# A change to a kernel

A Trainium2 kernel in Tile for eight cores. Each change is traced through the code before it is run; then its result is given, and at the end why.

## The inputs

From the reference program:

~~~python
kernel_name = 'mk_flamingo_gated_d1_seqx_r2_091c78'
~~~

The reference program's inputs, by name, type and shape, before any split over the cores:

~~~text
x: bfloat16 [16, 256, 512]
ctx_1024: bfloat16 [16, 256, 512]
g_xattn: bfloat16 [1]
g_ffn: bfloat16 [1]
L0_xattn_Wq: bfloat16 [512, 512]
L0_xattn_Wk: bfloat16 [512, 512]
L0_xattn_Wv: bfloat16 [512, 512]
L0_xattn_Wo: bfloat16 [512, 512]
L0_xattn_bo: bfloat16 [512]
L0_ffn_router_w: bfloat16 [512, 8]
L0_ffn_w_gate: bfloat16 [8, 512, 256]
L0_ffn_w_up: bfloat16 [8, 512, 256]
L0_ffn_w_down: bfloat16 [8, 256, 512]
L0_ffn_ws_gate: bfloat16 [512, 512]
L0_ffn_ws_up: bfloat16 [512, 512]
L0_ffn_ws_down: bfloat16 [512, 512]
~~~

## The kernel

This version passes the check below.

~~~python
from concourse import mybir, bass
from concourse.libnrt import PhysicalAddress, get_dma_mask_from_physical, logical_to_physical_core_id
from concourse.masks import make_identity
BF = mybir.dt.bfloat16
F32 = mybir.dt.float32
AF = mybir.ActivationFunctionType
ALU = mybir.AluOpType
AX = mybir.AxisListType
SCALE = float(1.0 / (32.0 ** 0.5))
NEG = -1.0e30
def input_shard_spec():
    cores = ("core_a", "core_b", "hbm")
    return {"x": (cores, None, None), "ctx_1024": (cores, None, None)}
def kernel(tc, ins, outs):
    nc = tc.nc
    x, ctx, out = ins["x"], ins["ctx_1024"], outs[0]
    from contextlib import ExitStack
    with ExitStack() as st:
        sb = st.enter_context(tc.sbuf_pool(name="sb", bufs=1))
        wk = st.enter_context(tc.sbuf_pool(name="wk", bufs=2))
        ps = st.enter_context(tc.psum_pool(name="ps", bufs=1))
        def bank(dtype=F32, shape=None, tag="m", bufs=2, name="m"):
            return ps.tile(shape or [128, 512], dtype, tag=tag, bufs=bufs, name=name)
        every = []
        PE = mybir.EngineType.PE
        warm = sb.tile([128, 512], BF, name="warm")
        nc.vector.memset(warm[:], 0.0)
        half = sb.tile([128, 4], F32, name="half")
        nc.vector.memset(half[:], -0.5)
        tdum = sb.tile([128, 1], F32, name="tdum")
        nc.scalar.activation(out=tdum[:], in_=half[:, 0:1], func=AF.Exp)
        ident = sb.tile([128, 128], BF, name="ident")
        make_identity(nc, ident[:])
        maskU = sb.tile([128, 2, 128], BF, name="maskU")
        nc.gpsimd.memset(maskU[:], 0.0)
        nc.gpsimd.affine_select(
            out=maskU[:], in_=maskU[:], pattern=[[0, 2], [-1, 128]], compare_op=ALU.is_ge,
            fill=NEG, base=0, channel_multiplier=1,
        )
        xs = sb.tile([128, 4, 512], BF, name="xs")
        cT = [sb.tile([128, 4, 256], BF, name=f"cT{b}") for b in range(2)]
        xv = x.rearrange("b (t p) d -> p (b t) d", p=128)
        wkq = sb.tile([128, 8, 512], BF, name="wkq", tag="big0")
        wvo = sb.tile([128, 8, 512], BF, name="wvo", tag="big1")
        wT = {"k": wkq[:, 0:4, :], "q": wkq[:, 4:8, :], "v": wvo[:, 0:4, :], "o": wvo[:, 4:8, :]}
        wraw = {"q": sb.tile([128, 4, 512], BF, name="wraw", tag="cw0")[:]}
        gx = sb.tile([128, 2], BF, name="gx")
        bo = sb.tile([128, 512], BF, name="bo")
        rw = sb.tile([128, 4, 8], BF, name="rw")
        wsg = sb.tile([128, 4, 512], BF, name="wsg")
        wsu = sb.tile([128, 4, 512], BF, name="wsu")
        wsd = sb.tile([128, 4, 512], BF, name="wsd")
        cflat = ctx.rearrange("b t d -> (b t) d")
        qv = ins["L0_xattn_Wq"].rearrange("(a p) d -> p a d", p=128)
        nc.sync.dma_start(out=xs[:, 0, :], in_=xv[:, 0, :])
        nc.scalar.dma_start(out=xs[:, 1, :], in_=xv[:, 1, :])
        nc.sync.dma_start_transpose(out=wT["k"][:, :, 0:256], in_=ins["L0_xattn_Wk"][0:256, :])
        nc.sync.dma_start_transpose(out=cT[0][:], in_=cflat[0:256, :])
        nc.scalar.dma_start(out=wraw["q"][:, 0:2, :], in_=qv[:, 0:2, :])
        nc.sync.dma_start_transpose(out=wT["k"][:, :, 256:512], in_=ins["L0_xattn_Wk"][256:512, :])
        nc.scalar.dma_start(out=wraw["q"][:, 2:4, :], in_=qv[:, 2:4, :])
        nc.sync.dma_start_transpose(out=wT["v"], in_=ins["L0_xattn_Wv"][:, :])
        nc.scalar.dma_start(out=xs[:, 2:4, :], in_=xv[:, 2:4, :])
        nc.sync.dma_start_transpose(out=cT[1][:], in_=cflat[256:512, :])
        nc.sync.dma_start_transpose(out=wT["o"], in_=ins["L0_xattn_Wo"][:, :])
        nc.gpsimd.dma_start(out=gx[:, 0:1], in_=ins["g_xattn"].rearrange("(a o) -> a o", a=1).broadcast_to([128, 1]))
        nc.gpsimd.dma_start(out=gx[:, 1:2], in_=ins["g_ffn"].rearrange("(a o) -> a o", a=1).broadcast_to([128, 1]))
        nc.gpsimd.dma_start(out=rw[:], in_=ins["L0_ffn_router_w"].rearrange("(a p) e -> p a e", p=128))
        nc.gpsimd.dma_start(out=bo[:], in_=ins["L0_xattn_bo"].rearrange("(a o) -> a o", a=1).broadcast_to([128, 512]))
        nc.sync.dma_start(out=wsg[:], in_=ins["L0_ffn_ws_gate"].rearrange("(a p) f -> p a f", p=128))
        nc.sync.dma_start(out=wsu[:], in_=ins["L0_ffn_ws_up"].rearrange("(a p) f -> p a f", p=128))
        wg, wu, wd = [], [], []
        for e in range(8):
            g = sb.tile([128, 4, 256], BF, name=f"wg{e}")
            u = sb.tile([128, 4, 256], BF, name=f"wu{e}")
            wg.append(g)
            wu.append(u)
        def load_gu():
            for e in range(8):
                nc.sync.dma_start(out=wg[e][:], in_=ins["L0_ffn_w_gate"][e].rearrange("(a p) f -> p a f", p=128))
                yield 1
                nc.sync.dma_start(out=wu[e][:], in_=ins["L0_ffn_w_up"][e].rearrange("(a p) f -> p a f", p=128))
                yield 1
        gu_loads = load_gu()
        for _ in range(4):
            next(gu_loads)
        for e in range(0, 8, 2):
            wd.append(sb.tile([128, 2, 2, 512], BF, name=f"wd{e}"))
        def load_down():
            nc.gpsimd.dma_start(out=wsd[:], in_=ins["L0_ffn_ws_down"].rearrange("(a p) f -> p a f", p=128))
            for e2 in range(4):
                nc.gpsimd.dma_start(
                    out=wd[e2][:], in_=ins["L0_ffn_w_down"][2 * e2 : 2 * e2 + 2].rearrange("e (a p) d -> p e a d", p=128)
                )
        def evac(out_ap, in_ap, eng):
            if eng == "a":
                nc.scalar.copy(out=out_ap, in_=in_ap)
            else:
                nc.vector.tensor_copy(out=out_ap, in_=in_ap)
        def ln_stats(src, nt, name):
            mv = sb.tile([128, nt, 2], F32, name=f"mv{name}")
            for t in range(nt):
                bs = wk.tile([128, 6], F32, name="bs")
                nc.vector.bn_stats(out=bs[:], in_=src[:, t, :])
                nc.vector.bn_aggr(out=mv[:, t, :], in_=bs[:])
            rs = sb.tile([128, nt], F32, name=f"rs{name}")
            nc.vector.tensor_scalar(out=rs[:], in0=mv[:, :, 1], scalar1=1e-5, scalar2=None, op0=ALU.add)
            nc.gpsimd.tensor_tensor(out=rs[:], in0=rs[:], in1=half[:, 0:nt], op=ALU.pow)
            return mv, rs
        def ln_norm(src, nt, st_, dst):
            mv, rs = st_
            for t in range(nt):
                nc.vector.tensor_scalar(
                    out=dst[:, t, :], in0=src[:, t, :], scalar1=mv[:, t, 0:1], scalar2=rs[:, t : t + 1],
                    op0=ALU.subtract, op1=ALU.mult,
                )
        def transpose_tok(src, dst, eng, tag="m"):
            pt = bank(BF, [128, 4, 256], tag=tag)
            for kd in range(4):
                for t in range(2):
                    nc.tensor.transpose(pt[:, kd, t * 128 : (t + 1) * 128], src[:, t, kd * 128 : (kd + 1) * 128], ident[:])
            for q in range(2):
                evac(dst[q] if isinstance(dst[q], bass.AP) else dst[q][:], pt[:, 2 * q : 2 * q + 2, :], eng[q])
        def transpose_w(n, half_, tag, eng):
            pt = bank(BF, [128, 4, 256], tag=tag)
            for kd in range(4):
                for o in range(2):
                    nc.tensor.transpose(
                        pt[:, kd, o * 128 : (o + 1) * 128], wraw[n][:, 2 * half_ + o, kd * 128 : (kd + 1) * 128], ident[:]
                    )
            dst = wT[n][:, :, half_ * 256 : (half_ + 1) * 256]
            if eng == "b":
                evac(dst[:, 0:2, :], pt[:, 0:2, :], "v")
                evac(dst[:, 2:4, :], pt[:, 2:4, :], "a")
            else:
                evac(dst, pt[:], eng)
            yield 530
        xT = [[sb.tile([128, 2, 256], BF, name=f"xT{b}_{q}") for q in range(2)] for b in range(2)]
        heads = {}
        vA = [sb.tile([128, 2, 16, 33], BF, name=f"vA{b}") for b in range(2)]
        xn = sb.tile([128, 4, 512], BF, name="xn", tag="cw1")
        for b in range(2):
            nc.gpsimd.memset(vA[b][:, :, :, 32:33], 1.0)
        def proj_T(n, b, hp, eng, tag="m", split=False):
            n_og = 1 if split else 2
            for g0 in range(2 * hp, 2 * hp + 2, n_og):
                p = bank(F32, [128, n_og, 256], tag=tag)
                dst = sb.tile([128, n_og, 256], BF, name=f"{n}T{b}_{g0}")
                for o2 in range(n_og):
                    og = g0 + o2
                    for kd in range(4):
                        nc.tensor.matmul(
                            p[:, o2, :], lhsT=wT[n][:, kd, og * 128 : (og + 1) * 128],
                            rhs=cT[b][:, kd, :] if n == "k" else xT[b][kd // 2][:, kd % 2, :],
                            start=(kd == 0), stop=(kd == 3),
                        )
                    heads[n, b, og] = dst[:, o2, :]
                    if o2 < n_og - 1:
                        yield 525
                if n == "k":
                    evac(dst[:], p[:], eng)
                elif eng == "a":
                    nc.scalar.mul(out=dst[:], in_=p[:], mul=SCALE)
                else:
                    nc.vector.tensor_scalar(out=dst[:], in0=p[:], scalar1=SCALE, scalar2=None, op0=ALU.mult)
                yield 525
        def proj_v(b, t, eng, tag="m", h0=0, nh=16):
            p = bank(F32, [128, nh * 32], tag=tag)
            for kd in range(4):
                nc.tensor.matmul(
                    p[:], lhsT=cT[b][:, kd, t * 128 : (t + 1) * 128], rhs=wT["v"][:, kd, h0 * 32 : (h0 + nh) * 32],
                    start=(kd == 0), stop=(kd == 3),
                )
                if kd == 1:
                    yield 33 * nh
            evac(vA[b][:, t, h0 : h0 + nh, 0:32], p[:].rearrange("p (h d) -> p h d", h=nh), eng)
            yield 33 * nh
        def run(g):
            for _ in g:
                pass
        ysb = [sb.tile([128, 2, 512], BF, name=f"ysb{b}") for b in range(2)]
        def att_S(u):
            b, og, hf = u["id"]
            rs = (2 * hf, 2 * hf + 1)
            S = ps.tile([128, 2, 512], F32, tag="s", bufs=2, name="s")
            for i, r in enumerate(rs):
                nc.tensor.matmul(
                    S[:, i, :].rearrange("p (a k) -> p a k", a=4)[:, 0:3:2, :], lhsT=ident[:], rhs=maskU[:],
                    start=True, stop=False, skip_group_check=True,
                )
            for i, r in enumerate(rs):
                sl = slice(32 * r, 32 * r + 32)
                nc.tensor.matmul(
                    S[:, i, 0:128], lhsT=heads["q", b, og][sl, 0:128], rhs=heads["k", b, og][sl, 0:128],
                    start=False, stop=True, tile_position=(32 * r, 0), skip_group_check=True,
                )
            for i, r in enumerate(rs):
                sl = slice(32 * r, 32 * r + 32)
                nc.tensor.matmul(
                    S[:, i, 128:384], lhsT=heads["q", b, og][sl, 128:256], rhs=heads["k", b, og][sl, 0:256],
                    start=False, stop=True, tile_position=(32 * r, 0), skip_group_check=True,
                )
            m0 = wk.tile([128, 2], F32, name="m0", bufs=3)
            m1 = wk.tile([128, 2], F32, name="m1", bufs=3)
            nc.vector.tensor_reduce(out=m0[:], in_=S[:, :, 0:128], axis=AX.X, op=ALU.max, negate=True)
            nc.vector.tensor_reduce(out=m1[:], in_=S[:, :, 128:384], axis=AX.X, op=ALU.max, negate=True)
            E_ = wk.tile([128, 2, 384], BF, name="E_", bufs=4)
            for i in range(2):
                nc.scalar.activation(out=E_[:, i, 0:128], in_=S[:, i, 0:128], func=AF.Exp, bias=m0[:, i : i + 1])
            for i in range(2):
                nc.scalar.activation(out=E_[:, i, 128:384], in_=S[:, i, 128:384], func=AF.Exp, bias=m1[:, i : i + 1])
            u["E"] = E_
        def att_T(u, eng):
            u["P"] = wk.tile([128, 2, 384], BF, name="P", bufs=4)
            if eng == "dma":
                nc.sync.dma_start_transpose(
                    out=u["P"][:].rearrange("p h (c q) -> p (h c) q", c=3), in_=u["E"][:].rearrange("p h k -> p (h k)")
                )
                return
            pp = bank(BF, [128, 2, 384], tag="a")
            for i in range(2):
                for k3 in range(3):
                    nc.tensor.transpose(pp[:, i, k3 * 128 : (k3 + 1) * 128], u["E"][:, i, k3 * 128 : (k3 + 1) * 128], ident[:])
            evac(u["P"][:], pp[:], eng)
        def att_V(u):
            b, og, hf = u["id"]
            P = u["P"]
            Y = bank(F32, [128, 2, 2, 33], tag="a")
            for i in range(2):
                h = og * 4 + 2 * hf + i
                nc.tensor.matmul(Y[:, 0, i, :], lhsT=P[:, i, 0:128], rhs=vA[b][:, 0, h, :], start=True, stop=True)
                nc.tensor.matmul(Y[:, 1, i, :], lhsT=P[:, i, 128:256], rhs=vA[b][:, 0, h, :], start=True, stop=False)
                nc.tensor.matmul(Y[:, 1, i, :], lhsT=P[:, i, 256:384], rhs=vA[b][:, 1, h, :], start=False, stop=True)
            rc = wk.tile([128, 2, 2, 1], F32, name="rc", bufs=3)
            nc.vector.reciprocal(out=rc[:], in_=Y[:, :, :, 32:33])
            nc.vector.tensor_tensor(
                out=ysb[b][:, :, (og * 4 + 2 * hf) * 32 : (og * 4 + 2 * hf + 2) * 32].rearrange("p a (h d) -> p a h d", h=2),
                in0=Y[:, :, :, 0:32], in1=rc[:].broadcast_to([128, 2, 2, 32]), op=ALU.mult,
            )
        tg = sb.tile([128, 2], F32, name="tg")
        xb = sb.tile([128, 4, 512], F32, name="xb", tag="big2")
        tgbo = sb.tile([128, 512], F32, name="tgbo")
        yT = [sb.tile([128, 4, 256], BF, name=f"yT{b}") for b in range(2)]
        x2 = [sb.tile([128, 2, 512], F32, name=f"x2_{b}") for b in range(2)]
        x2n = [sb.tile([128, 2, 512], BF, name=f"x2n{b}") for b in range(2)]
        x2T = [sb.tile([128, 4, 256], BF, name=f"x2T{b}") for b in range(2)]
        wbc = [None, None]
        def post_steps(b):
            keep = {}
            def flip(src, dst):
                if b == 0:
                    transpose_tok(src, [dst[:, 0:2, :], dst[:, 2:4, :]], "aa" if dst is yT[b] else "vv", tag="m")
                else:
                    for t in range(2):
                        nc.sync.dma_start_transpose(out=dst[:, :, t * 128 : (t + 1) * 128], in_=src[:, t, :])
            def s0():
                flip(ysb[b], yT[b])
            def s1(t):
                p = bank(tag="ma"[b])
                for kd in range(4):
                    nc.tensor.matmul(
                        p[:], lhsT=yT[b][:, kd, t * 128 : (t + 1) * 128], rhs=wT["o"][:, kd, :],
                        start=(kd == 0), stop=(kd == 3),
                    )
                nc.vector.scalar_tensor_tensor(
                    out=x2[b][:, t, :], in0=p[:], scalar=tg[:, 0:1], in1=xb[:, 2 * b + t, :], op0=ALU.mult, op1=ALU.add
                )
                if t == 1:
                    keep["ln"] = ln_stats(x2[b], 2, f"f{b}")
            def s1b():
                ln_norm(x2[b], 2, keep["ln"], x2n[b])
            def s2():
                flip(x2n[b], x2T[b])
            wts = sb.tile([128, 2, 8], BF, name=f"wts{b}")
            def s3():
                lp = bank(F32, [128, 2, 8], tag="a")
                for t in range(2):
                    for kd in range(4):
                        nc.tensor.matmul(
                            lp[:, t, :], lhsT=x2T[b][:, kd, t * 128 : (t + 1) * 128], rhs=rw[:, kd, :],
                            start=(kd == 0), stop=(kd == 3),
                        )
                lg = sb.tile([128, 2, 8], F32, name=f"lg{b}")
                nc.vector.tensor_copy(out=lg[:], in_=lp[:])
                srt = sb.tile([128, 2, 8], F32, name=f"srt{b}")
                ew = sb.tile([128, 2, 8], F32, name=f"ew{b}")
                sm = sb.tile([128, 2], F32, name=f"sm{b}")
                for t in range(2):
                    nc.vector.max(out=srt[:, t, :], in_=lg[:, t, :])
                nm = sb.tile([128, 2], F32, name=f"nm{b}")
                nc.vector.tensor_scalar(out=nm[:], in0=srt[:, :, 0], scalar1=-1.0, scalar2=None, op0=ALU.mult)
                for t in range(2):
                    nc.scalar.activation(
                        out=ew[:, t, :], in_=lg[:, t, :], func=AF.Exp, bias=nm[:, t : t + 1], accum_out=sm[:, t : t + 1]
                    )
                keep.update(lg=lg, srt=srt, ew=ew, sm=sm)
            def s3b():
                lg, srt, ew, sm = keep["lg"], keep["srt"], keep["ew"], keep["sm"]
                rsm = sb.tile([128, 2], F32, name=f"rsm{b}")
                nc.vector.reciprocal(out=rsm[:], in_=sm[:])
                for t in range(2):
                    nc.vector.scalar_tensor_tensor(
                        out=ew[:, t, :], in0=lg[:, t, :], scalar=srt[:, t, 5:6], in1=ew[:, t, :], op0=ALU.is_ge, op1=ALU.mult
                    )
                    nc.vector.tensor_scalar(
                        out=wts[:, t, :], in0=ew[:, t, :], scalar1=rsm[:, t : t + 1], scalar2=None, op0=ALU.mult
                    )
                wbc[b] = sb.tile([128, 8, 256], BF, name=f"wbc{b}", tag=f"cw{b}")
            def s4(ep):
                p = bank(F32, [128, 2, 256], tag="a")
                for e2 in range(2):
                    for t in range(2):
                        nc.tensor.matmul(
                            p[:, e2, t * 128 : (t + 1) * 128],
                            lhsT=wts[:, t, ep * 2 + e2 : ep * 2 + e2 + 1].broadcast_to([128, 128]), rhs=ident[:],
                            start=True, stop=True,
                        )
                evac(wbc[b][:, ep * 2 : ep * 2 + 2, :], p[:], "va"[ep % 2])
            return s0, s1, s1b, s2, s3, s3b, s4
        hs = [sb.tile([128, 20, 256], BF, name=f"hs{b}", tag=f"big{3 + b}") for b in range(2)]
        def glu(b, k, tanh, own, pool_scale):
            wg_, wu_, f0, dst, e = (wsg, wsu, 256 * k, 2 * k, None) if k < 2 else (wg[k - 2], wu[k - 2], 0, 2 * k, k - 2)
            if own:
                g = bank(F32, [128, 2, 256])[:]
                u = bank(F32, [128, 2, 256])[:]
            else:
                gu = ps.tile([128, 2, 2, 256], F32, tag="s", bufs=2, name="s")
                g, u = gu[:, 0], gu[:, 1]
            def mm(w_, o, ft):
                fs = slice(f0 + ft * 128, f0 + (ft + 1) * 128)
                for kd in range(4):
                    nc.tensor.matmul(o[:, ft, :], lhsT=w_[:, kd, fs], rhs=x2T[b][:, kd, :], start=(kd == 0), stop=(kd == 3))
            s = wk.tile([128, 2, 256], BF, name="s_act", bufs=3)
            def act():
                if tanh:
                    th = wk.tile([128, 2, 256], F32, name="th", bufs=2)
                    nc.scalar.activation(out=th[:], in_=g, func=AF.Tanh, scale=0.5)
                    return th
                nc.scalar.activation(out=s[:], in_=g, func=AF.Silu)
            mm(wg_, g, 0)
            yield 525
            mm(wg_, g, 1)
            if own:
                th = act()
            yield 525
            mm(wu_, u, 0)
            yield 525
            mm(wu_, u, 1)
            if not own:
                th = act()
            if tanh:
                nc.vector.scalar_tensor_tensor(out=s[:], in0=th[:], scalar=1.0, in1=g, op0=ALU.add, op1=ALU.mult)
            sc = 0.5
            h = hs[b][:, dst : dst + 2, :] if e is None else wk.tile([128, 2, 256], BF, name="h", bufs=3)[:]
            if tanh:
                nc.vector.scalar_tensor_tensor(out=h, in0=u, scalar=sc, in1=s[:], op0=ALU.mult, op1=ALU.mult)
            else:
                nc.vector.tensor_tensor(out=h, in0=u, in1=s[:], op=ALU.mult)
            if e is not None:
                for ft in range(2):
                    (nc.gpsimd if pool_scale else nc.vector).tensor_tensor(
                        out=hs[b][:, dst + ft, :], in0=h[:, ft, :], in1=wbc[b][:, e, :], op=ALU.mult
                    )
            yield 525
        oc = [sb.tile([128, 512 if i < 3 else 256], BF, name=f"oc{i}") for i in range(5)]
        every.extend(sb.tile([128, 7, 512], BF, name=f"ev{c}", tag=f"big{c}") for c in range(3))
        PIECES = ((0, 0, 0, 512), (0, 1, 0, 512), (1, 0, 0, 512), (1, 1, 0, 256), (1, 1, 256, 256))
        def down(k):
            b, t, c0, n = PIECES[k]
            p = bank(F32, [128, n])
            ts_ = slice(t * 128, (t + 1) * 128)
            for j in range(20):
                rhs = wsd[:, j, c0 : c0 + n] if j < 4 else wd[(j - 4) // 4][:, (j - 4) // 2 % 2, (j - 4) % 2, c0 : c0 + n]
                nc.tensor.matmul(p[:], lhsT=hs[b][:, j, ts_], rhs=rhs, start=(j == 0), stop=(j == 19))
                if j % 2 == 1 and j < 19:
                    yield n
            nc.vector.scalar_tensor_tensor(
                out=oc[k][:], in0=p[:], scalar=tg[:, 1:2], in1=x2[b][:, t, c0 : c0 + n], op0=ALU.mult, op1=ALU.add
            )
            yield n
        def chain(*gs):
            for g in gs:
                yield from g
        def call(f, *a):
            f(*a)
            yield 500
        def pump(g, ns):
            while ns > 0:
                got = next(g, None)
                if got is None:
                    return
                ns -= got
        ET = mybir.EngineType
        mctx = tc.manual_schedule(engines={ET.PE, ET.DVE, ET.Activation, ET.Pool})
        mctx.__enter__()
        def heat(n):
            wps = bank(tag="a")
            for _ in range(n):
                nc.tensor.matmul(wps[:], lhsT=warm[:, 0:128], rhs=warm[:], start=True, stop=True)
        heat(10)
        ln0 = ln_stats(xs[:, 0:2, :], 2, "1a")
        run(transpose_w("q", 0, "m", "a"))
        ln_norm(xs[:, 0:2, :], 2, ln0, xn[:, 0:2, :])
        transpose_tok(xn[:, 0:2, :], xT[0], "vv", tag="m")
        heat(2)
        run(proj_T("k", 0, 0, "a", tag="a"))
        run(proj_T("q", 0, 0, "v", split=True))
        units = [{"id": (b, og, hf)} for b in range(2) for og in range(4) for hf in range(2)]
        att_S(units[0])
        run(transpose_w("q", 1, "a", "a"))
        run(proj_T("k", 0, 1, "a"))
        run(proj_v(0, 0, "a"))
        ln1 = ln_stats(xs[:, 2:4, :], 2, "1b")
        nc.scalar.activation(out=tg[:], in_=gx[:], func=AF.Tanh)
        mctx.__exit__(None, None, None)
        mctx = tc.manual_schedule(engines={ET.PE, ET.Pool, ET.SP})
        mctx.__enter__()
        att_S(units[1])
        run(proj_v(0, 1, "a"))
        fill = chain(
            proj_T("q", 0, 1, "v"), proj_T("k", 1, 0, "a"), call(transpose_tok, xn[:, 2:4, :], xT[1], "vv"),
            proj_T("q", 1, 0, "a"),
        )
        fill2 = chain(proj_v(1, 0, "a"), proj_v(1, 1, "a"), proj_T("k", 1, 1, "a"), proj_T("q", 1, 1, "a"))
        p0 = post_steps(0)
        p1 = post_steps(1)
        moe0 = chain(*[glu(0, k, True, k < 4, True) for k in range(10)])
        BY_PE = (0, 1, 7)
        for i in range(18):
            if i == 6:
                run(fill)
            if i == 10:
                run(fill2)
            if i < 16:
                att_T(units[i], "va"[i % 2] if i in BY_PE else "dma")
            if 4 <= i < 16:
                next(gu_loads, None)
            if i == 2:
                ln_norm(xs[:, 2:4, :], 2, ln1, xn[:, 2:4, :])
            if i + 2 < 16:
                att_S(units[i + 2])
            if i < 6:
                pump(fill, 350)
            elif i in (8, 9):
                pump(fill2, 1050)
            elif i >= 12:
                pump(moe0, 700)
            if i - 1 in BY_PE and i != 8:
                att_V(units[i - 1])
            if i >= 2 and i - 2 not in BY_PE:
                att_V(units[i - 2])
            if i == 0:
                nc.gpsimd.tensor_scalar(out=tgbo[:], in0=bo[:], scalar1=tg[:, 0:1], scalar2=None, op0=ALU.mult)
                for t in range(4):
                    nc.gpsimd.tensor_tensor(out=xb[:, t, :], in0=xs[:, t, :], in1=tgbo[:], op=ALU.add)
            if i < 6:
                pump(fill, 350)
            elif i == 6:
                pump(fill2, 1050)
            elif i == 7:
                pump(fill2, 1050)
                att_V(units[7])
            elif i == 8:
                p0[0]()
            elif i == 9:
                p0[1](0)
                p0[1](1)
            elif i == 10:
                heat(7)
                p0[2]()
            elif i == 11:
                p0[3]()
            elif i == 12:
                p0[4]()
                pump(moe0, 700)
            elif i == 13:
                p0[5]()
                pump(moe0, 700)
            elif i in (14, 15):
                p0[6](2 * (i - 14))
                pump(moe0, 350)
                p0[6](2 * (i - 14) + 1)
                pump(moe0, 350)
            else:
                pump(moe0, 700)
        p1[0]()
        load_down()
        pump(moe0, 4200)
        p1[1](0)
        p1[1](1)
        rest = chain(moe0, down(0), down(1))
        pump(rest, 5200)
        p1[2]()
        p1[3]()
        pump(rest, 4200)
        p1[4]()
        pump(rest, 1050)
        p1[5]()
        pump(rest, 1050)
        for ep in range(4):
            p1[6](ep)
            pump(rest, 500)
        run(rest)
        moe1 = chain(*[glu(1, k, False, False, False) for k in range(10)])
        ov = out.rearrange("(r b) (t p) d -> b t p r d", b=2, t=2)
        every.extend(sb.tile([128, 7, 256], BF, name=f"ev{c}") for c in (3, 4))
        with tc.collective(replica_groups=[list(range(8))], shared_outs=[e[:] for e in every], sems=4) as cc:
            def phys(arm, rank):
                first = arm.logical - arm.logical % 8
                return logical_to_physical_core_id(first + rank, arm.node_id_4, trn_type="TRN2")
            def piece(k, r0, r1):
                b, t, c0, n = PIECES[k]
                return ov[b, t][:, r0:r1, c0 : c0 + n]
            def ship(sem, ks):
                for k in ks:
                    nc.scalar.dma_start(out=piece(k, 0, 1), in_=oc[k][:])
                dsts = [every[k][:] for k in ks]
                for arm in tc.SwitchCoreId([ET.Pool, ET.SP], n=256):
                    rank = arm.logical % 8
                    root = phys(arm, 0)
                    if rank == 0:
                        cc.wait_entry_barrier(synchronizes=dsts)
                        total = sum(
                            bin(get_dma_mask_from_physical(phys(arm, r), root)).count("1") for r in range(1, 8)
                        )
                        cc.wait_inc(cc.sems[sem], total * len(ks), acquire=dsts)
                        for k in ks:
                            nc.sync.dma_start(out=piece(k, 1, 8), in_=every[k][:])
                    else:
                        pa = PhysicalAddress.from_phys(root, node_id=arm.node_id_4)
                        for k in ks:
                            cc.remote_dma(
                                every[k][:, rank - 1, :], oc[k][:], remote_sem=cc.sems[sem],
                                pid=pa.pnc, routing_id=pa.rid,
                                dma_engine_mask=get_dma_mask_from_physical(int(arm.pa.phys), root),
                            )
            pump(moe1, 4200)
            ship(0, [0, 1])
            run(moe1)
            run(down(2))
            ship(1, [2])
            run(down(3))
            ship(2, [3])
            run(down(4))
            ship(3, [4])
        mctx.__exit__(None, None, None)
~~~

## The check

Each version is built for the chip and then run in the instruction-level simulator with its race detector on. The run must end, and the outputs must be finite and agree with the reference within bounds. A version can fail by a data race, a semaphore race, a deadlock, NaN or inf, wrong values, a read of memory that it has not written, or a refusal by the build. The simulator fills memory that was never written with NaN and refuses most reads of bytes that still belong to an earlier tile. Tile gives a tile its slot at its first write; tiles of one tag take their slots in the order in which the code first writes them, while other ready work may be reordered; a deadlock over slots is found when the kernel is built. The race detector takes semaphore waits and drains, with what follows from them, as order. Queue order serves between TensorE's matmuls and transposes, except in the row-tile case below; on another engine it does not order a compute instruction's write after an earlier compute instruction's read, whatever the distance. It also counts as data races, when nothing orders them, two engines on one PSUM bank and 32-partition quadrant, reads included; two matmuls from different row tiles of one tiling mode into one bank and quadrant; and two Pool instructions in which different Q7 cores both read or both write the same 16 partitions, the cores being counted from each operand's start partition. A wait on an engine's compute instruction covers its earlier compute instructions. Most reads of SBUF or PSUM bytes last written under another tensor's name are refused, padding included.

## Change 1, to the kernel above

~~~diff
--- before.py
+++ after.py
@@ -407,19 +407,17 @@
         run(proj_T("q", 0, 0, "v", split=True))
         units = [{"id": (b, og, hf)} for b in range(2) for og in range(4) for hf in range(2)]
         att_S(units[0])
+        att_S(units[1])
         run(transpose_w("q", 1, "a", "a"))
         run(proj_T("k", 0, 1, "a"))
-        run(proj_v(0, 0, "a"))
         ln1 = ln_stats(xs[:, 2:4, :], 2, "1b")
-        nc.scalar.activation(out=tg[:], in_=gx[:], func=AF.Tanh)
         mctx.__exit__(None, None, None)
         mctx = tc.manual_schedule(engines={ET.PE, ET.Pool, ET.SP})
         mctx.__enter__()
-        att_S(units[1])
-        run(proj_v(0, 1, "a"))
+        nc.scalar.activation(out=tg[:], in_=gx[:], func=AF.Tanh)
         fill = chain(
-            proj_T("q", 0, 1, "v"), proj_T("k", 1, 0, "a"), call(transpose_tok, xn[:, 2:4, :], xT[1], "vv"),
-            proj_T("q", 1, 0, "a"),
+            proj_v(0, 0, "a"), proj_v(0, 1, "a"), proj_T("q", 0, 1, "v"), proj_T("k", 1, 0, "a"),
+            call(transpose_tok, xn[:, 2:4, :], xT[1], "vv"), proj_T("q", 1, 0, "a"),
         )
         fill2 = chain(proj_v(1, 0, "a"), proj_v(1, 1, "a"), proj_T("k", 1, 1, "a"), proj_T("q", 1, 1, "a"))
         p0 = post_steps(0)
@@ -439,7 +437,9 @@
                 ln_norm(xs[:, 2:4, :], 2, ln1, xn[:, 2:4, :])
             if i + 2 < 16:
                 att_S(units[i + 2])
-            if i < 6:
+            if i < 2:
+                pump(fill, 1050)
+            elif i < 6:
                 pump(fill, 350)
             elif i in (8, 9):
                 pump(fill2, 1050)
@@ -453,7 +453,9 @@
                 nc.gpsimd.tensor_scalar(out=tgbo[:], in0=bo[:], scalar1=tg[:, 0:1], scalar2=None, op0=ALU.mult)
                 for t in range(4):
                     nc.gpsimd.tensor_tensor(out=xb[:, t, :], in0=xs[:, t, :], in1=tgbo[:], op=ALU.add)
-            if i < 6:
+            if i == 1:
+                pump(fill, 1050)
+            elif 1 < i < 6:
                 pump(fill, 350)
             elif i == 6:
                 pump(fill2, 1050)
~~~

### Trace

**1. The hunks.**
- Hunk 1, first part: `att_S(units[1])` moves up to follow `att_S(units[0])`, inside the schedule that fixes PE, DVE, Activation and Pool. It touches tag `s` (2 slots), `m0`, `m1` and `E_`.
- Hunk 1, second part: `proj_v(0, 0, "a")` and `proj_v(0, 1, "a")` leave straight-line code and become the head of `fill`. They touch tag `m` and `vA[0]`. The Tanh that writes `tg` moves into the second schedule, where Activation is not fixed.
- Hunk 2: the first pump site takes 1050 for i < 2 and 350 for i from 2 to 5.
- Hunk 3: the second pump site changes from `if i < 6` to `if i == 1` with `elif 1 < i < 6`, at the head of a long elif chain.

**2. The earlier `att_S(units[1])`.** Its id is (0, 0, 1), so it reads `heads["q", 0, 0]` and `heads["k", 0, 0]`. Are they written by then? `proj_T("k", 0, 0, "a", tag="a")` covers og 0 and 1 in one group, and `proj_T("q", 0, 0, "v", split=True)` covers og 0 and og 1. Both run to their end before it. `maskU` and `ident` come from the start. The `S` tile is the second of tag `s`, which has two slots, so it waits for no release. `E_` has four slots and `m0`, `m1` have three. On PE, `transpose_w("q", 1, "a", "a")` and `proj_T("k", 0, 1, "a")` follow, and neither needs a result of this unit. There is no cycle here.

**3. The moved Tanh.** It reads `gx`, filled by two Pool-queue DMAs, and writes `tg`. The first reader of `tg` is the Pool `tensor_scalar` on `tgbo` at i = 0, after it in the code. Tile tracks the dependency, so the order holds although Activation is no longer fixed.

**4. Are both halves of `vA[0]` ready when `att_V` first runs?** The first call is at i = 1: `if i - 1 in BY_PE and i != 8: att_V(units[i - 1])`, unit 0. It reads `vA[0][:, 0, ...]` and `vA[0][:, 1, ...]`. Each `proj_v` yields `33 * nh` = 528 twice, and its `evac` stands before the second yield.
- i = 0, first site: 1050 − 528 = 522, then −6. All of `proj_v(0, 0)` is issued, its evacuation included.
- i = 1, first site: the same arithmetic issues all of `proj_v(0, 1)`, before the `att_V` line of that trip.

The ones column is set by the Pool memset. This read is sound.

**5. The remaining order inside `fill`.** At i = 1 the second site pumps 1050 = 525 + 525, which is `proj_T("q", 0, 1, "v")` complete. `att_S(units[4])`, id (0, 2, 0), is issued at i = 2 and needs q for og 2: it is there, and k for og 2 was made before the loop. At i = 2, `ln_norm` writes `xn[:, 2:4, :]`, then two pumps of 350 issue the two halves of `proj_T("k", 1, 0, "a")`. At i = 3 the first pump issues `transpose_tok` on `xn[:, 2:4, :]`, after that `ln_norm`. The second issues the first half of `proj_T("q", 1, 0, "a")`, and i = 4 finishes it. At i = 6 `run(fill)` finds nothing left, and `att_S(units[8])` has its heads.

**6. The second site at i = 0.** Which arm does i = 0 now take? Before the change `if i < 6` caught it. Now the arms read:
- `if i == 1:` is false.
- `elif 1 < i < 6:` is false, since 1 < 0 fails.
- `elif i == 6:` and on through 7, 8, 9, 10, 11, 12 and 13, and `elif i in (14, 15):`, are all false.
- `else: pump(moe0, 700)` is taken.

The final arm was meant for i = 16 and 17. So trip 0 pumps the expert work of batch 0.

**7. What that pump issues.** `moe0` starts with `glu(0, 0, True, True, True)`. With k = 0 the weights are `wsg` and `wsu`, and `own` makes `g` and `u` from `bank`. Running it: `mm(wg_, g, 0)`, yield 525, leaving 175; then `mm(wg_, g, 1)` and the Tanh `act()`, yield 525, stop. That is eight matmuls, each with `rhs=x2T[b][:, kd, :]`, b = 0, in 256 columns.

**8. Who writes `x2T[0]` before that?** `x2T` is created by `sb.tile([128, 4, 256], BF, name=f"x2T{b}")` with no memset. Its only writer is `s2`, `flip(x2n[b], x2T[b])`, which for b = 0 is `transpose_tok(..., "vv", tag="m")`. That is `p0[3]()`, called at i = 11. Its source `x2n[0]` is itself only written at i = 10. At i = 0 no instruction has written a byte of `x2T[0]`. Tile tracks a read after a write only for writes traced earlier, so nothing moves these matmuls behind i = 11; PE's order is fixed by `manual_schedule(engines={ET.PE, ET.Pool, ET.SP})` as well. The tile also has no slot yet at this read, since its first write comes later.

**9. Could the early `g` block tag `m` first?** It holds one of the two slots of tag `m` until the `scalar_tensor_tensor` that reads it in the trip-12 pump. Between, `fill`, `fill2` and `post_steps(0)` use `m` one tile at a time, or at least finish each before the next must start. Slots come from a free pool, so one free slot carries them. No cycle follows from the printed lines, though how the builder treats a tile read before its slot exists is not shown.

**10. Consequence for the values.** `glu` resumes at i = 12 with `mm(wu_, u, 0)` on a good `x2T[0]`, but `g` was made of unwritten bytes. In the simulator those are NaN if the read is let through, and would reach `hs[0]`, `oc` and the output. The read itself comes first.

**11. Weighing.** The moved scores, the `proj_v` counts and the Tanh all close. One fault remains and is certain on every schedule: at i = 0 the elif chain falls to `else: pump(moe0, 700)`, and the matmuls read `x2T[0]` eleven trips before its first write. The forecast is a read of never-written memory. NaN further on, or a slot deadlock at build, is the less likely form of the same fault.

Verdict before the run: it reads memory that it has not written, or goes out of bounds (chance of passing: 3 in 100).

### Result

The version read memory that it had not written, or went out of bounds.

~~~text
concourse.bass_interp.WorkerFailure: Worker process crashed during simulation: 1 (exit code 1), 2 (exit code 1), 3 (exit code 1), 4 (exit code 1), 5 (exit code 1), 6 (exit code 1), 7 (exit code 1), 8 (exit code 1)
Worker 1 raised RuntimeError: Attempt to read data for sbuf tensor x2T0_192 (id: 61) accessed memory that's uninitialized
(The other workers' errors are in this exception's `raised`, and on stderr.)
~~~

## Trying a fix

Steps 6 to 8 found it. The message's tensor `x2T0_192` is `x2T[0]`, read by the gate matmuls of the stray `pump(moe0, 700)` at i = 0. The closing arm must again serve only trips 16 and 17, leaving trip 0's second site empty.

~~~diff
--- before.py
+++ after.py
@@ -484,5 +484,5 @@
                 p0[6](2 * (i - 14) + 1)
                 pump(moe0, 350)
-            else:
+            elif i >= 16:
                 pump(moe0, 700)
         p1[0]()
~~~

Trip 0 now issues only `proj_v(0, 0)` from its pumps, and `moe0` first runs at i = 12, after `p0[3]()` has written `x2T[0]`. Trips 16 and 17 keep their pump. `vA[0]`, the heads and `xT[1]` are still filled before their readers. The risk left is a hidden slot cycle on tags `m`, `a` or `s` from the moved scores and projections; each finishes its tile before the next needs it, so a pass is likely. Chance of passing: 91 in 100.

The patched version passed the check.

The run confirms that the stray pump was the only fault the check met: with `elif i >= 16:` the version passes (it was not run on a chip). The patch cures the fault. Trip 0's second site stays empty, `moe0` starts at trip 12, and nothing of the change or its overlap is given up. The head of the chain was another place: `if i < 2: pump(fill, 1050 * i)` also pumps nothing at trip 0.

## Why change 1 failed

The rule that decides the case, that memory must be written before it is read, comes from the check and the message. In the kernel before the change, `if i < 6` at the head of the chain caught trip 0 and kept it out of the last arm.

The result on a chip would suffer too (not run): by the code, `g` would be computed from leftover SBUF bytes and carried through `s` into `hs[0]` and the output.

The trace in hindsight. Step 6 decided it, by walking trip 0 through the arms to the last one; steps 7 and 8 followed it to the tile. All three hold.

The result settles step 9's doubt: the build accepted the early read, and no slot deadlock was reported. Step 10's NaN further on was not reached. The moved scores, the `proj_v` pumps and the moved Tanh also stand in the patched version, which passed.

To carry over. When an `if i < 6` at the head of an elif chain is narrowed, run each index it used to catch through the remaining arms to the final `else`, and check that what that arm issues has its inputs written by that trip.
